# Zero-operand filler matmuls on the tensor engine, issued before its semaphore waits during the prologue and the two attention layers

A Trainium2 kernel in raw Bass, reviewed for correctness before it was run.

## The reference

~~~python
import numpy as np
import jax
import jax.numpy as jnp
def _softmax(x, axis=-1):
    return jax.nn.softmax(x, axis=axis)
def _gelu(x):
    return jax.nn.gelu(x, approximate=True)
def _silu(x):
    return jax.nn.silu(x)
def _sigmoid(x):
    return jax.nn.sigmoid(x)
def _layernorm(x, axis=-1, eps=1e-05):
    m = jnp.mean(x, axis=axis, keepdims=True)
    v = jnp.var(x, axis=axis, keepdims=True)
    return (x - m) / jnp.sqrt(v + eps)
def _scatter_add(tgt, idx, src, axis=0):
    return tgt.at[idx].add(src)
def _segment_sum(src, seg, n):
    return jax.ops.segment_sum(src, seg, n)
kernel_name = 'mk_conv_attn_hybrid_d2_conv_nchw256_r4_1123e7'
def setup_inputs(seed: int=0):
    np.random.seed(seed)
    _w = jnp.asarray
    def _rec_inputs():
        import jax
        import jax.numpy as jnp
        _gk = jax.random.key(seed)
        x = -0.0002928 + 1 * jax.random.normal(jax.random.fold_in(_gk, 1), (4, 64, 16, 16), jnp.float32)
        return x
    x = _rec_inputs()
    def _L0_conv_setup():
        import jax, jax.numpy as jnp
        import numpy as np
        HEADS = 4
        HEAD_DIM = 32
        DIM = 64
        EPS = 1e-12
        key = jax.random.key(seed)
        ks = jax.random.split(key, 5)
        inner = HEADS * HEAD_DIM
        x = jax.random.normal(ks[0], (4, DIM, 16, 16), dtype=jnp.float32)
        g = jax.random.normal(ks[1], (DIM,), dtype=jnp.float32) * 0.02 + 1.0
        w_qkv = jax.random.normal(ks[2], (3 * inner, DIM), dtype=jnp.float32) * DIM ** (-0.5)
        w_out = jax.random.normal(ks[3], (DIM, inner), dtype=jnp.float32) * inner ** (-0.5)
        b_out = jax.random.normal(ks[4], (DIM,), dtype=jnp.float32) * 0.01
        return {'x': x, 'g': g, 'w_qkv': w_qkv, 'w_out': w_out, 'b_out': b_out}
    _L0_conv_all = _L0_conv_setup()
    _L0_conv_in = {k: v for k, v in _L0_conv_all.items() if k in ('g', 'w_qkv', 'w_out', 'b_out')}
    del _L0_conv_all
    def _L1_attn_setup():
        import jax, jax.numpy as jnp
        import numpy as np
        EMBD = 64
        HEAD = 4
        HEAD_DIM = EMBD // HEAD
        key = jax.random.key(seed)
        ks = jax.random.split(key, 5)
        B, S = (16, 256)
        scale = 1.0 / np.sqrt(EMBD)
        return {'x': jax.random.normal(ks[0], (B, S, EMBD), dtype=jnp.float32), 'W_qkv': jax.random.normal(ks[1], (EMBD, 3 * EMBD), dtype=jnp.float32) * scale, 'b_qkv': jax.random.normal(ks[2], (3 * EMBD,), dtype=jnp.float32) * 0.01, 'W_out': jax.random.normal(ks[3], (EMBD, EMBD), dtype=jnp.float32) * scale, 'b_out': jax.random.normal(ks[4], (EMBD,), dtype=jnp.float32) * 0.01}
    _L1_attn_all = _L1_attn_setup()
    _L1_attn_in = {k: v for k, v in _L1_attn_all.items() if k in ('W_qkv', 'b_qkv', 'W_out', 'b_out')}
    del _L1_attn_all
    def _L1_ffn_setup():
        import jax, jax.numpy as jnp
        import numpy as np
        TOP_K = 2
        key = jax.random.key(seed)
        ks = jax.random.split(key, 4)
        B, L, D, H, E = (8, 1024, 64, 256, 8)
        s = 0.02
        return {'x': jax.random.normal(ks[0], (B, L, D), jnp.float32), 'Wg': jax.random.normal(ks[1], (D, E), jnp.float32) * s, 'bg': jnp.zeros((E,), jnp.float32), 'W1': jax.random.normal(ks[2], (E, D, H), jnp.float32) * s, 'b1': jnp.zeros((E, H), jnp.float32), 'W2': jax.random.normal(ks[3], (E, H, D), jnp.float32) * s, 'b2': jnp.zeros((E, D), jnp.float32)}
    _L1_ffn_all = _L1_ffn_setup()
    _L1_ffn_in = {k: v for k, v in _L1_ffn_all.items() if k in ('Wg', 'bg', 'W1', 'b1', 'W2', 'b2')}
    del _L1_ffn_all
    return {'x': x, 'L0_conv_g': _L0_conv_in['g'], 'L0_conv_w_qkv': _L0_conv_in['w_qkv'], 'L0_conv_w_out': _L0_conv_in['w_out'], 'L0_conv_b_out': _L0_conv_in['b_out'], 'L1_attn_W_qkv': _L1_attn_in['W_qkv'], 'L1_attn_b_qkv': _L1_attn_in['b_qkv'], 'L1_attn_W_out': _L1_attn_in['W_out'], 'L1_attn_b_out': _L1_attn_in['b_out'], 'L1_ffn_Wg': _L1_ffn_in['Wg'], 'L1_ffn_bg': _L1_ffn_in['bg'], 'L1_ffn_W1': _L1_ffn_in['W1'], 'L1_ffn_b1': _L1_ffn_in['b1'], 'L1_ffn_W2': _L1_ffn_in['W2'], 'L1_ffn_b2': _L1_ffn_in['b2']}
def reference(x, L0_conv_g, L0_conv_w_qkv, L0_conv_w_out, L0_conv_b_out, L1_attn_W_qkv, L1_attn_b_qkv, L1_attn_W_out, L1_attn_b_out, L1_ffn_Wg, L1_ffn_bg, L1_ffn_W1, L1_ffn_b1, L1_ffn_W2, L1_ffn_b2):
    import jax
    import jax.numpy as jnp
    def _L0_conv_ref(x, g, w_qkv, w_out, b_out):
        import jax, jax.numpy as jnp
        import numpy as np
        HEADS = 4
        HEAD_DIM = 32
        DIM = 64
        EPS = 1e-12
        b, c, h, w = x.shape
        n = h * w
        xn = x * jax.lax.rsqrt(jnp.mean(x * x, axis=1, keepdims=True) + EPS) * g[None, :, None, None]
        qkv = jnp.einsum('bchw,oc->bohw', xn, w_qkv)
        q, k, v = jnp.split(qkv, 3, axis=1)
        def to_bhnd(t):
            return t.reshape(b, HEADS, HEAD_DIM, n).transpose(0, 1, 3, 2)
        q, k, v = (to_bhnd(q), to_bhnd(k), to_bhnd(v))
        scale = HEAD_DIM ** (-0.5)
        sim = jnp.einsum('bhid,bhjd->bhij', q, k) * scale
        attn = jax.nn.softmax(sim, axis=-1)
        out = jnp.einsum('bhij,bhjd->bhid', attn, v)
        out = out.transpose(0, 1, 3, 2).reshape(b, HEADS * HEAD_DIM, h, w)
        return jnp.einsum('bchw,oc->bohw', out, w_out) + b_out[None, :, None, None]
    def _L1_attn_ref(x, W_qkv, b_qkv, W_out, b_out):
        import jax, jax.numpy as jnp
        import numpy as np
        EMBD = 64
        HEAD = 4
        HEAD_DIM = EMBD // HEAD
        B, S, E = x.shape
        qkv = x @ W_qkv + b_qkv
        q, k, v = jnp.split(qkv, 3, axis=-1)
        q = q.reshape(B, S, HEAD, HEAD_DIM).transpose(0, 2, 1, 3)
        k = k.reshape(B, S, HEAD, HEAD_DIM).transpose(0, 2, 1, 3)
        v = v.reshape(B, S, HEAD, HEAD_DIM).transpose(0, 2, 1, 3)
        att = jnp.einsum('bhqd,bhkd->bhqk', q, k) / jnp.sqrt(jnp.float32(HEAD_DIM))
        causal = jnp.tril(jnp.ones((S, S), dtype=bool))
        att = jnp.where(causal, att, -jnp.inf)
        att = jax.nn.softmax(att, axis=-1)
        out = jnp.einsum('bhqk,bhkd->bhqd', att, v)
        out = out.transpose(0, 2, 1, 3).reshape(B, S, E)
        return out @ W_out + b_out
    def _L1_ffn_ref(x, Wg, bg, W1, b1, W2, b2):
        import jax, jax.numpy as jnp
        import numpy as np
        TOP_K = 2
        B, L, D = x.shape
        E = W1.shape[0]
        xf = x.reshape(-1, D)
        gate_logits = xf @ Wg + bg
        top_w, top_i = jax.lax.top_k(gate_logits, TOP_K)
        top_w = jax.nn.softmax(top_w, axis=-1)
        w_dense = jnp.sum(jax.nn.one_hot(top_i, E, dtype=xf.dtype) * top_w[..., None], axis=1)
        out = jnp.zeros_like(xf)
        for e in range(E):
            h = jax.nn.gelu(xf @ W1[e] + b1[e], approximate=False)
            out = out + w_dense[:, e:e + 1] * (h @ W2[e] + b2[e])
        return out.reshape(B, L, D)
    def _gn(v, G=32, eps=1e-05):
        B_, C_, H_, W_ = v.shape
        g = v.reshape(B_, G, C_ // G, H_, W_)
        m = jnp.mean(g, axis=(2, 3, 4), keepdims=True)
        s = jnp.var(g, axis=(2, 3, 4), keepdims=True)
        return ((g - m) / jnp.sqrt(s + eps)).reshape(v.shape)
    def _ln_c(v, eps=1e-06):
        m = jnp.mean(v, axis=1, keepdims=True)
        s = jnp.var(v, axis=1, keepdims=True)
        return (v - m) / jnp.sqrt(s + eps)
    def _ln_t(v, eps=1e-05):
        m = jnp.mean(v, axis=-1, keepdims=True)
        s = jnp.var(v, axis=-1, keepdims=True)
        return (v - m) / jnp.sqrt(s + eps)
    def _to_tokens(v):
        B_, C_, H_, W_ = v.shape
        return v.reshape(B_, C_, H_ * W_).transpose(0, 2, 1)
    def _from_tokens(t, like):
        B_, C_, H_, W_ = like.shape
        return t.transpose(0, 2, 1).reshape(B_, C_, H_, W_)
    x = x + _L0_conv_ref(_gn(x), L0_conv_g, L0_conv_w_qkv, L0_conv_w_out, L0_conv_b_out)
    t = _to_tokens(x)
    t = t + _L1_attn_ref(_ln_t(t), L1_attn_W_qkv, L1_attn_b_qkv, L1_attn_W_out, L1_attn_b_out)
    t = t + _L1_ffn_ref(_ln_t(t), L1_ffn_Wg, L1_ffn_bg, L1_ffn_W1, L1_ffn_b1, L1_ffn_W2, L1_ffn_b2)
    x = _from_tokens(t, x)
    return x
_drawn_inputs = setup_inputs
def setup_inputs(seed=0):
    import zlib
    import numpy as np
    out = dict(_drawn_inputs(seed))
    spreads = {'L1_ffn_bg': (0.0, 0.413), 'L1_ffn_b1': (0.0, 2.0), 'L1_ffn_b2': (0.0, 0.628)}
    factors = {'L0_conv_g': 5.889,
     'L0_conv_b_out': 32.844,
     'L1_attn_b_qkv': 29.685,
     'L1_attn_b_out': 32.614,
     'L1_ffn_W1': 14.0,
     'L1_ffn_Wg': 2.725}
    for name, (base, spread) in spreads.items():
        noise = np.random.default_rng([zlib.crc32(name.encode()), seed]).standard_normal(out[name].shape)
        drawn = base * np.exp(spread * noise) if base else spread * noise
        out[name] = jnp.asarray(drawn.astype(out[name].dtype))
    for name, factor in factors.items():
        out[name] = (out[name] * factor).astype(out[name].dtype)
    return out
~~~

## The kernel before

This version passed the check below.

~~~python
from contextlib import ExitStack
import concourse.bass as bass
from concourse import mybir
F32 = mybir.dt.float32
F32R = mybir.dt.float32r
BF16 = mybir.dt.bfloat16
U32 = mybir.dt.uint32
ALU = mybir.AluOpType
ACT = mybir.ActivationFunctionType
AX = mybir.AxisListType
P = 128
MASKED = -1e30
STEPS = (("center", 0, 0), ("scale", 0, 1), ("newton", 0, 4), ("project", 0, 6), ("maxima", 0, 9),
         ("probs", 0, 15), ("values", 0, 20), ("residual", 0, 25),
         ("center", 1, 27), ("scale", 1, 29), ("newton", 1, 32), ("project", 1, 34), ("maxima", 1, 37),
         ("probs", 1, 43), ("values", 1, 48), ("residual", 1, 53),
         ("center", 2, 55), ("scale", 2, 57), ("newton", 2, 60), ("gate", 2, 62))
SKEW = 10
def schedule(images):
    order = sorted((at + SKEW * b, b, i) for i, (_, _, at) in enumerate(STEPS) for b in range(images))
    return [(STEPS[i][0], STEPS[i][1], b) for _, b, i in order]
def hybrid_block(nc, x, g0, wqkv0, wout0, bout0, wqkv1, bqkv1, wout1, bout1, wg, bg, w1, b1, w2, b2, out):
    B, C, HH, WW = x.shape
    T = HH * WW
    H = 4
    D0 = wqkv0.shape[0] // 3 // H
    D1 = wqkv1.shape[1] // 3 // H
    E, _, F = w1.shape
    KT = T // P
    FT = F // P
    NK = E * FT
    TT = B * T // P
    HALF = B * T // 2
    assert (B, C, T, H, D0, D1, E, F) == (4, 64, 256, 4, 32, 16, 8, 256)
    SCALE = (float(D0) ** -0.5, float(D1) ** -0.5)
    EPS = (1e-12, 1e-5, 1e-5)
    GN_EPS = 1e-5
    L1 = T + P
    ORDER = schedule(B)
    SPREAD_AT = [max(e + 3, FT * e) for e in range(E)]
    seat, nth, follows = {}, {}, {}
    holder, kinds = [None] * 8, {}
    def take(key, first, n=1):
        kind = key[0]
        seat[key] = first
        nth[key] = kinds.get(kind, 0)
        kinds[kind] = nth[key] + 1
        follows[key] = sorted({k for k in holder[first:first + n] if k is not None}, key=str)
        for i in range(first, first + n):
            holder[i] = key
    take(("prep_g",), 0)
    take(("prep_t",), 2, 2)
    until = [0] * 8
    def place(key, i, last, n=1):
        first = min((f for f in range(0, 9 - n, n)), key=lambda f: max(until[f:f + n]))
        assert max(until[first:first + n]) <= i, key
        until[first:first + n] = [last + 1] * n
        take(key, first, n)
    for i, (step, l, b) in enumerate(ORDER):
        if step == "center":
            place(("norm", l, b), i, ORDER.index(("newton", l, b)))
        elif step == "project":
            place(("yq", l, b), i, i)
            place(("yk", l, b), i, i)
        elif step == "maxima":
            place(("s", l, b, 0), i, i, 2)
            place(("s", l, b, 1), i, i, 2)
        elif step == "probs":
            place(("t", l, b, 0), i, i, 2)
            place(("t", l, b, 1), i, i, 2)
        elif step == "values":
            place(("pv", l, b), i, i)
        elif step == "residual":
            place(("o", l, b), i, i)
        elif step == "gate":
            place(("logits", l, b), i, i)
        if (step, l, b) == ("values", 1, 0):
            place(("shift",), i, ORDER.index(("residual", 1, 0)))
    for k in range(NK):
        take(("h", k), 2 * (k % 2), 2)
    take(("gate_t",), 7)
    for e in range(E):
        take(("y", e), 4 + e % 2)
        take(("w", e), 6 + e % 2)
    with ExitStack() as ctx:
        def sb(name, shape, dt=F32):
            return ctx.enter_context(nc.sbuf_tensor(name, shape, dt))
        sems = {}
        def sem(name):
            if name not in sems:
                sems[name] = ctx.enter_context(nc.semaphore(name))
            return sems[name]
        bank = ctx.enter_context(nc.psum_tensor("bank", [P, 8, 512], F32))
        def ps(key, lo=0, hi=512, p0=0, p1=P, i=0):
            return bank[p0:p1, seat[key] + i, lo:hi]
        def two(key, lo=0, hi=512):
            return bank[:, seat[key]:seat[key] + 2, lo:hi]
        def full(key):
            return sem("full_" + key[0])
        def free(key):
            return sem("free_" + key[0])
        def claim(pe, key):
            for k in follows[key]:
                pe.wait_ge(free(k), nth[k] + 1)
        def filled(eng, key):
            eng.wait_ge(full(key), nth[key] + 1)
        def emptied(eng, key):
            eng.wait_ge(free(key), nth[key] + 1)
        X = sb("x", [P, B, T])
        dev = sb("dev", [P, B, T])
        sq = sb("sq", [P, B, T])
        rs2 = sb("rs2", [P, B, T])
        xr = sb("xr", [P, B, T])
        XN = sb("xn", [P, B, T])
        Q = sb("q", [P, B, L1])
        K = sb("k", [P, B, L1])
        V1 = sb("v1", [P, B, KT, H, 32])
        mx = sb("mx", [P, B, H, KT])
        diag = sb("diag", [P, B, H, KT, P], F32R)
        pr = sb("pr", [P, B, H, KT * T])
        rden = sb("rden", [P, B, T])
        dr = sb("dr", [P, B, T])
        att = sb("att", [P, B, T])
        ident = sb("ident", [P, P])
        identb = sb("identb", [P, P], BF16)
        cmask = sb("cmask", [P, 2, P], BF16)
        onesf = sb("onesf", [P, 32])
        onesr = sb("onesr", [P, P], F32R)
        avg = sb("avg", [P, P])
        centering = sb("centering", [P, P])
        pairs = sb("pairs", [P, P])
        eps = sb("eps", [P, 3])
        iota = sb("iota", [P, E])
        sel = sb("sel", [2 * E, E, 2, C], F32R)
        st6 = sb("st6", [P, B, 6])
        mv = sb("mv", [P, B, 2])
        gt = sb("gt", [P, 6, B])
        grow = sb("grow", [P, C])
        wq0 = sb("wq0", [P, 3, C])
        wg0 = sb("wg0", [P, 3, 2, C])
        w0t = sb("w0t", [P, 3, P])
        wo0 = sb("wo0", [P, P])
        wo0t = sb("wo0t", [P, P])
        bcol = sb("bcol", [P, 2])
        w_raw = sb("w_raw", [P, 3 * C])
        wgate = sb("wgate", [P, E])
        w_qk = sb("w_qk", [P, 2, H, 32])
        bqkv = sb("bqkv", [P, 3])
        wo1t = sb("wo1t", [P, 2, C])
        w1_sb = sb("w1_sb", [P, E, F])
        w2_sb = sb("w2_sb", [P, NK, C])
        b1_raw = sb("b1_raw", [NK, P])
        b2_raw = sb("b2_raw", [E, 2, C])
        b1c = sb("b1c", [P, NK])
        b2c = sb("b2c", [P, E])
        bgate = sb("bgate", [P, E])
        lg = sb("lg", [P, TT, E])
        m8 = sb("m8", [P, TT, 8])
        i8 = sb("i8", [P, TT, 8], U32)
        i2 = sb("i2", [P, 2, TT])
        df = sb("df", [P, TT])
        th = sb("th", [P, TT])
        wt = sb("wt", [P, 2, TT])
        eq = sb("eq", [P, 2, TT, E])
        wd = sb("wd", [P, TT // 2, 2, E])
        wT = sb("wT", [2 * E, 2, HALF], F32R)
        hid = sb("hid", [P, 3, 2, HALF])
        wc = sb("wc", [P, 2, HALF])
        yw = sb("yw", [P, 2, HALF])
        acc = sb("acc", [P, HALF])
        ld = {n: sem("ld_" + n) for n in ("x", "a", "g", "b", "c", "w1", "w2")}
        stored = sem("stored")
        consts = sem("consts")
        cst = sem("cst")
        stats = sem("stats")
        gact = sem("gact")
        prep_v = sem("prep_v")
        prep_g = sem("prep_g")
        prep_a = sem("prep_a")
        S = {(n, l): sem(f"{n}{l}") for l in range(3) for n in ("dev", "sq", "lnv", "r0", "rs2", "xr", "t2", "xn")}
        S |= {(n, l): sem(f"{n}{l}") for l in range(2) for n in ("diag", "lden", "rden", "dr", "a", "att")}
        gsteps = sem("gsteps")
        tanh = sem("tanh")
        wt_hi = sem("wt_hi")
        hused = sem("hused")
        summed = sem("summed")
        result = sem("result")
        block = ctx.enter_context(nc.Block())
        def f32(ap):
            return ap.bitcast(F32)
        xo = x.rearrange("b c h w -> c b (h w)")
        oo = out.rearrange("b c h w -> c b (h w)")
        @block.sync
        def _(sp):
            sp.dma_start(X[0:C, :, :], xo).then_inc(ld["x"], 16)
            sp.dma_start(wo0[0:C, :], wout0).then_inc(ld["g"], 16)
            sp.dma_start(wo0[C:P, :], wout0).then_inc(ld["g"], 16)
            sp.dma_start(b1_raw[:, :], b1.rearrange("e (j p) -> (e j) p", p=P)).then_inc(ld["g"], 16)
            for r in range(2):
                sp.dma_start(b2_raw[:, r, :], b2).then_inc(ld["g"], 16)
            for p0 in (0, C):
                sp.dma_start(w_raw[p0:p0 + C, :], wqkv1).then_inc(ld["c"], 16)
            for l, b_ in ((0, bout0), (1, bout1)):
                for p0 in (0, C):
                    sp.dma_start(bcol[p0:p0 + C, l:l + 1], b_.rearrange("(c o) -> c o", o=1)).then_inc(ld["b"], 16)
            sp.wait_ge(consts, 3)
            sp.dma_start(wgate[0:C, :], wg).then_inc(ld["c"], 16)
            sp.dma_start(bgate[:, :], bg.partition_broadcast(P)).then_inc(ld["c"], 16)
            bh = bqkv1.rearrange("(s h d o) -> h s d o", s=3, h=H, o=1)
            for h in range(H):
                for s in range(3):
                    sp.dma_start(bqkv[32 * h:32 * h + D1, s:s + 1], bh[h, s]).then_inc(ld["b"], 16)
            for h in range(H):
                for r in range(2):
                    sp.dma_start(wo1t[32 * h:32 * h + D1, r, :], wout1[D1 * h:D1 * h + D1, :]).then_inc(ld["b"], 16)
            for p0 in (0, C):
                sp.dma_start(w1_sb[p0:p0 + C, :, :], w1.rearrange("e c f -> c e f")).then_inc(ld["w1"], 16)
            sp.dma_start(w2_sb[:, :, :], w2.rearrange("e (j p) c -> p (e j) c", p=P)).then_inc(ld["w2"], 16)
            sp.wait_ge(result, 1)
            sp.dma_start(oo[:, 0:2, :], acc[0:C, :].rearrange("p (b t) -> p b t", b=2)).then_inc(stored, 16)
            sp.wait_ge(stored, 32)
        LD_B = 16 * (4 + 3 * H + 2 * H)
        @block.gpsimd
        def _(pool):
            nc.gpsimd.memset(wgate[:, :], 0.0).then_inc(consts, 1)
            nc.gpsimd.memset(bqkv[:, :], 0.0).then_inc(consts, 1)
            nc.gpsimd.memset(wo1t[:, :, :], 0.0).then_inc(consts, 1)
            nc.gpsimd.memset(ident[:, :], 0.0).then_inc(consts, 1)
            nc.gpsimd.memset(pairs[:, :], 0.5).then_inc(consts, 1)
            nc.gpsimd.memset(cmask[:, :, :], 0.0).then_inc(consts, 1)
            pool.wait_ge(consts, 6)
            nc.gpsimd.affine_select(out=ident[:, :], in_=ident[:, :], compare_op=ALU.not_equal, fill=1.0,
                                    base=0, pattern=[[-1, P]], channel_multiplier=1).then_inc(consts, 1)
            pv = pairs[:, :].rearrange("p (g r) -> p g r", r=2)
            nc.gpsimd.affine_select(out=pv, in_=pv, compare_op=ALU.is_ge, fill=0.0, base=0,
                                    pattern=[[-2, C], [0, 2]], channel_multiplier=1).then_inc(consts, 1)
            nc.gpsimd.affine_select(out=cmask[:, 0, :], in_=cmask[:, 0, :], compare_op=ALU.is_ge, fill=MASKED,
                                    base=0, pattern=[[-1, P]], channel_multiplier=1).then_inc(consts, 1)
            nc.gpsimd.affine_select(out=cmask[:, 1, :], in_=cmask[:, 1, :], compare_op=ALU.is_ge, fill=MASKED,
                                    base=0, pattern=[[1, P]], channel_multiplier=-1).then_inc(consts, 1)
            pool.wait_ge(consts, 8)
            nc.gpsimd.affine_select(out=pv, in_=pv, compare_op=ALU.is_ge, fill=0.0, base=1,
                                    pattern=[[2, C], [0, 2]], channel_multiplier=-1).then_inc(consts, 1)
            nc.gpsimd.iota(iota[:, :], pattern=[[1, E]], base=0, channel_multiplier=0,
                           allow_small_or_imprecise_dtypes=True).then_inc(consts, 1)
            nc.gpsimd.memset(w_qk[:, :, :, :], 0.0).then_inc(consts, 1)
            nc.gpsimd.memset(V1[:, :, :, :, :], 0.0).then_inc(consts, 1)
            def pad_qk():
                pool.wait_ge(ld["c"], 16 * 4)
                pool.wait_ge(consts, 13)
                nc.gpsimd.tensor_copy(w_qk[:, :, :, 0:D1],
                                      w_raw[:, 0:2 * C].rearrange("p (s h d) -> p s h d", s=2, h=H)).then_inc(prep_g, 1)
            def scale(l, b):
                pool.wait_ge(S["r0", l], b + 1)
                nc.gpsimd.tensor_tensor(xr[:, b, :], dev[:, b, :], sq[:, b, :], ALU.mult).then_inc(S["xr", l], 1)
            def maxima(l, b):
                for p in range(2):
                    emptied(pool, ("s", l, b, p))
                    for h in (2 * p, 2 * p + 1):
                        for q in range(KT):
                            nc.gpsimd.tensor_scalar(diag[:, b, h, q, :], ident[:, :], mx[:, b, h, q:q + 1], -1.0,
                                                    ALU.mult, ALU.mult).then_inc(S["diag", l], 1)
            for step, l, b in ORDER:
                if step == "scale" and l == 0:
                    scale(l, b)
                if step == "maxima":
                    maxima(l, b)
                    if (l, b) == (0, 0):
                        pad_qk()
            for e in range(E):
                emptied(pool, ("y", e))
                if e == 0:
                    nc.gpsimd.tensor_tensor(acc[0:C, :], yw[0:C, 0, :], X[0:C, 0:2, :].rearrange("p b t -> p (b t)"), ALU.add).then_inc(summed, 1)
                    pool.wait_ge(summed, 1)
                    nc.gpsimd.tensor_tensor(acc[C:P, :], yw[C:P, 0, :], X[C:P, 2:4, :].rearrange("p b t -> p (b t)"), ALU.add).then_inc(summed, 1)
                elif e < E - 1:
                    pool.wait_ge(summed, e + 1)
                    nc.gpsimd.tensor_tensor(acc[:, :], acc[:, :], yw[:, e % 2, :], ALU.add).then_inc(summed, 1)
        @block.scalar
        def _(act):
            act.dma_start(X[C:P, :, :], xo).then_inc(ld["x"], 16)
            act.dma_start(wq0[:, :, :], wqkv0.rearrange("(t p) c -> p t c", p=P)).then_inc(ld["a"], 16)
            act.dma_start(grow[:, :], g0.partition_broadcast(P)).then_inc(ld["a"], 16)
            nc.scalar.preload_act_table_set("natural_log_exp_and_others")
            act.wait_ge(stats, 4)
            nc.scalar.activation(gt[:, 3, :], gt[:, 2, :], ACT.Ln).then_inc(gact, 1)
            act.wait_ge(gact, 1)
            nc.scalar.activation(gt[:, 3, :], gt[:, 3, :], ACT.Exp, scale=-0.5).then_inc(gact, 1)
            def prep_transposed():
                filled(act, ("prep_t",))
                nc.scalar.activation(w0t[:, :, :], ps(("prep_t",), 0, 3 * P).rearrange("p (t o) -> p t o", t=3),
                                     ACT.Copy, scale=-0.5).then_inc(prep_a, 1)
                nc.scalar.activation(wo0t[:, :], ps(("prep_t",), 0, P, i=1), ACT.Copy).then_inc(prep_a, 1)
                nc.scalar.activation(b1c[:, :], ps(("prep_t",), P, P + NK, i=1), ACT.Copy).then_inc(prep_a, 1)
                nc.scalar.activation(b2c[:, :], ps(("prep_t",), 2 * P, 2 * P + E, i=1), ACT.Copy).then_inc(free(("prep_t",)), 1)
            def center(l, b):
                act.wait_ge(S["dev", l], b + 1)
                centred = ps(("norm", l, b), 0, T) if l else dev[:, b, :]
                nc.scalar.activation(sq[:, b, :], centred, ACT.Square).then_inc(S["sq", l], 1)
            def scale(l, b):
                key = ("norm", l, b)
                filled(act, key)
                nc.scalar.activation(sq[:, b, :], ps(key, T, 2 * T), ACT.Ln, bias=eps[:, l:l + 1]).then_inc(S["lnv", l], 1)
                act.wait_ge(S["lnv", l], b + 1)
                nc.scalar.activation(sq[:, b, :], sq[:, b, :], ACT.Exp, scale=-0.5).then_inc(S["r0", l], 1)
                act.wait_ge(S["r0", l], b + 1)
                nc.scalar.activation(rs2[:, b, :], sq[:, b, :], ACT.Square).then_inc(S["rs2", l], 1)
            def project(l, b):
                key = ("yq", l, b)
                filled(act, key)
                if l == 0:
                    nc.scalar.activation(Q[:, b, :], ps(key, 0, L1), ACT.Copy).then_inc(free(key), 1)
                else:
                    act.wait_ge(consts, 14)
                    nc.scalar.activation(V1[:, b, 0, :, 0:D1], ps(key, T, T + C).rearrange("p (h d) -> p h d", h=H), ACT.Copy)
                    if b == 0:
                        act.wait_ge(ld["b"], LD_B)
                    nc.scalar.activation(Q[:, b, 0:T], ps(key, 0, T), ACT.Identity, bias=bqkv[:, 0:1]).then_inc(free(key), 1)
            def probs(l, b):
                n = (512, L1)[l]
                for p in range(2):
                    key = ("t", l, b, p)
                    filled(act, key)
                    nc.scalar.activation(pr[:, b, 2 * p:2 * p + 2, 0:n], two(key, 0, n), ACT.Exp,
                                         scale=SCALE[l]).then_inc(free(key), 1)
            def values(l, b):
                key = ("pv", l, b)
                filled(act, key)
                nc.scalar.activation(rden[:, b, :], ps(key, T, 2 * T), ACT.Ln).then_inc(S["lden", l], 1)
                act.wait_ge(S["lden", l], b + 1)
                nc.scalar.activation(rden[:, b, :], rden[:, b, :], ACT.Exp, scale=-1.0).then_inc(S["rden", l], 1)
            run = {"center": center, "scale": scale, "project": project, "probs": probs, "values": values}
            for step, l, b in ORDER:
                if step in run:
                    run[step](l, b)
                if (step, l, b) == ("center", 0, 0):
                    prep_transposed()
            def gelus(k):
                filled(act, ("h", k))
                if k >= 3:
                    e, j = divmod(k - 3, FT)
                    if j == FT - 1:
                        filled(act, ("y", e))
                    else:
                        act.wait_ge(hused, e + 1)
                nc.scalar.activation(hid[:, k % 3, :, :], two(("h", k)), ACT.Gelu,
                                     bias=b1c[:, k:k + 1]).then_inc(free(("h", k)), 1)
            def spread_out(k):
                for e in range(E):
                    if SPREAD_AT[e] == k:
                        key = ("w", e)
                        filled(act, key)
                        if e >= 2:
                            emptied(act, ("y", e - 2))
                        nc.scalar.activation(wc[:, e % 2, :], ps(key), ACT.Copy).then_inc(free(key), 1)
            for k in range(NK):
                gelus(k)
                if k == 0:
                    act.wait_ge(gsteps, 3)
                    nc.scalar.activation(th[:, :], df[:, :], ACT.Tanh, scale=0.5).then_inc(tanh, 1)
                spread_out(k)
                if k == 2:
                    filled(act, ("gate_t",))
                    nc.scalar.activation(wT[:, 0, :], ps(("gate_t",), p1=2 * E), ACT.Copy).then_inc(wt_hi, 1)
            act.wait_ge(result, 1)
            act.dma_start(oo[:, 2:4, :], acc[C:P, :].rearrange("p (b t) -> p b t", b=2)).then_inc(stored, 16)
            act.wait_ge(stored, 32)
        @block.vector
        def _(dve):
            nc.vector.memset(onesf[:, :], 1.0)
            nc.vector.memset(avg[:, :], 1.0 / P)
            nc.vector.memset(centering[:, :], 1.0)
            for l in range(3):
                i = nc.vector.memset(eps[:, l:l + 1], EPS[l])
            i.then_inc(cst, 1)
            dve.wait_ge(cst, 1)
            nc.vector.tensor_copy(onesr[:, :], centering[:, :]).then_inc(cst, 1)
            dve.wait_ge(consts, 7)
            nc.vector.tensor_copy(identb[:, :], ident[:, :]).then_inc(cst, 1)
            dve.wait_ge(cst, 2)
            nc.vector.tensor_tensor(centering[:, :], ident[:, :], avg[:, :], ALU.subtract).then_inc(cst, 1)
            dve.wait_ge(ld["x"], 32)
            for b in range(B):
                i = nc.vector.bn_stats(st6[:, b, :], X[:, b, :])
            i.then_inc(stats, 1)
            dve.wait_ge(stats, 1)
            for b in range(B):
                i = nc.vector.bn_aggr(mv[:, b, :], st6[:, b, :])
            i.then_inc(stats, 1)
            dve.wait_ge(ld["a"], 32)
            for t in range(3):
                for r in range(2):
                    i = nc.vector.tensor_tensor(wg0[:, t, r, :], wq0[:, t, :], grow[:, :], ALU.mult)
            i.then_inc(prep_v, 1)
            filled(dve, ("prep_g",))
            gmv = ps(("prep_g",), 0, 2 * B).rearrange("p (b s) -> p b s", s=2)
            nc.vector.tensor_tensor(gt[:, 0, :], mv[:, :, 0], gmv[:, :, 0], ALU.subtract).then_inc(stats, 1)
            dve.wait_ge(stats, 3)
            link = sem("group_chain")
            nc.vector.tensor_tensor(gt[:, 1, :], gt[:, 0, :], gt[:, 0, :], ALU.mult).then_inc(link, 1)
            dve.wait_ge(link, 1)
            nc.vector.scalar_tensor_tensor(gt[:, 2, :], gt[:, 1, :], GN_EPS, gmv[:, :, 1], ALU.add, ALU.add).then_inc(stats, 1)
            dve.wait_ge(gact, 2)
            nc.vector.tensor_tensor(gt[:, 4, :], gt[:, 3, :], gt[:, 3, :], ALU.mult).then_inc(link, 1)
            dve.wait_ge(link, 2)
            nc.vector.tensor_tensor(gt[:, 5, :], gt[:, 4, :], gt[:, 2, :], ALU.mult).then_inc(link, 1)
            dve.wait_ge(link, 3)
            nc.vector.tensor_scalar(gt[:, 4, :], gt[:, 5, :], -0.5, 1.5, ALU.mult, ALU.add).then_inc(link, 1)
            dve.wait_ge(link, 4)
            nc.vector.tensor_tensor(gt[:, 0, :], gt[:, 3, :], gt[:, 4, :], ALU.mult).then_inc(link, 1)
            dve.wait_ge(link, 5)
            nc.vector.scalar_tensor_tensor(gt[:, 1, :], gmv[:, :, 0], -1.0, gt[:, 0, :], ALU.mult, ALU.mult).then_inc(free(("prep_g",)), 1)
            emptied(dve, ("prep_g",))
            for b in range(B):
                nc.vector.tensor_scalar(dev[:, b, :], X[:, b, :], gt[:, 0, b:b + 1], gt[:, 1, b:b + 1],
                                        ALU.mult, ALU.add).then_inc(S["dev", 0], 1)
            def selectors():
                for e in range(E):
                    for s in range(2):
                        i = nc.vector.tensor_copy(sel[:, e, s, :], ident[0:2 * E, E * s + e:E * s + e + 1].to_broadcast([2 * E, C]))
                i.then_inc(cst, 1)
            def newton(l, b):
                key = ("norm", l, b)
                if l:
                    dve.wait_ge(S["r0", l], b + 1)
                    nc.vector.scalar_tensor_tensor(xr[:, b, :], ps(key, 0, T), -0.5, sq[:, b, :],
                                                   ALU.mult, ALU.mult).then_inc(S["xr", l], 1)
                dve.wait_ge(S["rs2", l], b + 1)
                nc.vector.scalar_tensor_tensor(rs2[:, b, :], ps(key, T, 2 * T), EPS[l], rs2[:, b, :],
                                               ALU.add, ALU.mult).then_inc(free(key), 1)
                emptied(dve, key)
                dve.wait_ge(S["xr", l], b + 1)
                nc.vector.scalar_tensor_tensor(XN[:, b, :], rs2[:, b, :], -3.0, xr[:, b, :], ALU.add, ALU.mult).then_inc(S["xn", l], 1)
            def project(l, b):
                key = ("yk", l, b)
                filled(dve, key)
                if l == 0:
                    nc.vector.tensor_copy(K[:, b, :], ps(key, 0, L1)).then_inc(free(key), 1)
                else:
                    dve.wait_ge(consts, 14)
                    nc.vector.tensor_copy(V1[:, b, 1, :, 0:D1], ps(key, T, T + C).rearrange("p (h d) -> p h d", h=H))
                    if b == 0:
                        dve.wait_ge(ld["b"], LD_B)
                    nc.vector.tensor_scalar(K[:, b, 0:T], ps(key, 0, T), bqkv[:, 1:2], None, ALU.add).then_inc(free(key), 1)
            def maxima(l, b):
                for p in range(2):
                    key = ("s", l, b, p)
                    filled(dve, key)
                    heads = slice(2 * p, 2 * p + 2)
                    if l == 0:
                        i = nc.vector.tensor_reduce(mx[:, b, heads, :], two(key).rearrange("p h (q t) -> p h q t", q=KT), AX.X, ALU.max)
                    else:
                        nc.vector.tensor_reduce(mx[:, b, heads, 0], two(key, 0, P), AX.X, ALU.max)
                        i = nc.vector.tensor_reduce(mx[:, b, heads, 1], two(key, P, L1), AX.X, ALU.max)
                    i.then_inc(free(key), 1)
            def values(l, b):
                key = ("pv", l, b)
                dve.wait_ge(S["rden", l], b + 1)
                nc.vector.tensor_tensor(dr[:, b, :], ps(key, T, 2 * T), rden[:, b, :], ALU.mult).then_inc(S["dr", l], 1)
                nc.vector.tensor_tensor(att[:, b, :], ps(key, 0, T), rden[:, b, :], ALU.mult).then_inc(free(key), 1)
                dve.wait_ge(S["dr", l], b + 1)
                emptied(dve, key)
                nc.vector.scalar_tensor_tensor(att[:, b, :], dr[:, b, :], 2.0, att[:, b, :], ALU.subtract,
                                               ALU.mult).then_inc(S["att", l], 1)
            def residual(l, b):
                key = ("o", l, b)
                if b == 0:
                    dve.wait_ge(ld["b"], LD_B)
                if (l, b) == (1, 0):
                    filled(dve, ("shift",))
                    nc.vector.tensor_tensor(bcol[:, 1:2], bcol[:, 1:2], ps(("shift",), 0, 1), ALU.add).then_inc(free(("shift",)), 1)
                    emptied(dve, ("shift",))
                filled(dve, key)
                nc.vector.scalar_tensor_tensor(X[:, b, :], X[:, b, :], bcol[:, l:l + 1], ps(key, 0, T),
                                               ALU.add, ALU.subtract).then_inc(free(key), 1)
            def gate(l, b):
                key = ("logits", l, b)
                filled(dve, key)
                nc.vector.tensor_tensor(lg[:, KT * b:KT * b + KT, :], ps(key, 0, KT * E).rearrange("p (t e) -> p t e", e=E),
                                        bgate[:, :].rearrange("p (o e) -> p o e", o=1).to_broadcast([P, KT, E]),
                                        ALU.add).then_inc(free(key), 1)
            run = {"newton": newton, "project": project, "maxima": maxima,
                   "values": values, "residual": residual, "gate": gate}
            for step, l, b in ORDER:
                if step in run:
                    run[step](l, b)
                if (step, l, b) == ("project", 0, 0):
                    selectors()
            for b in range(B):
                emptied(dve, ("logits", 2, b))
            for t in range(TT):
                i = nc.vector.max(m8[:, t, :], lg[:, t, :])
            i.then_inc(gsteps, 1)
            dve.wait_ge(gsteps, 1)
            for t in range(TT):
                i = nc.vector.max_index(i8[:, t, :], m8[:, t, :], lg[:, t, :])
            i.then_inc(gsteps, 1)
            nc.vector.tensor_tensor(df[:, :], m8[:, :, 0], m8[:, :, 1], ALU.subtract).then_inc(gsteps, 1)
            dve.wait_ge(gsteps, 2)
            for s in range(2):
                i = nc.vector.tensor_copy(i2[:, s, :], i8[:, :, s])
            i.then_inc(gsteps, 1)
            dve.wait_ge(tanh, 1)
            nc.vector.tensor_scalar(wt[:, 0, :], th[:, :], 0.5, 0.5, ALU.mult, ALU.add)
            nc.vector.tensor_scalar(wt[:, 1, :], th[:, :], -0.5, 0.5, ALU.mult, ALU.add).then_inc(gsteps, 1)
            dve.wait_ge(gsteps, 5)
            for s in range(2):
                i = nc.vector.tensor_tensor(eq[:, s, :, :], iota[:, :].rearrange("p (o e) -> p o e", o=1).to_broadcast([P, TT, E]),
                                            i2[:, s, :].rearrange("p (t o) -> p t o", o=1).to_broadcast([P, TT, E]), ALU.is_equal)
            i.then_inc(gsteps, 1)
            dve.wait_ge(gsteps, 6)
            for s in range(2):
                i = nc.vector.tensor_tensor(eq[:, s, :, :], eq[:, s, :, :],
                                            wt[:, s, :].rearrange("p (t o) -> p t o", o=1).to_broadcast([P, TT, E]), ALU.mult)
            i.then_inc(gsteps, 1)
            dve.wait_ge(gsteps, 7)
            ev = eq[:, :, :, :].rearrange("p s (a j) e -> p s a j e", a=2)
            for a in range(2):
                i = nc.vector.tensor_tensor(wd[:, :, a, :], ev[:, 0, a, :, :], ev[:, 1, a, :, :], ALU.add)
            i.then_inc(gsteps, 1)
            dve.wait_ge(wt_hi, 1)
            nc.vector.tensor_tensor(wT[:, 1, :], ps(("gate_t",), p1=2 * E), f32(wT[:, 0, :]), ALU.subtract).then_inc(free(("gate_t",)), 1)
            for e in range(E):
                filled(dve, ("y", e))
                emptied(dve, ("w", e))
                if e >= 2:
                    dve.wait_ge(summed, e)
                nc.vector.scalar_tensor_tensor(yw[:, e % 2, :], ps(("y", e)), b2c[:, e:e + 1], wc[:, e % 2, :],
                                               ALU.add, ALU.mult).then_inc(free(("y", e)), 1)
            dve.wait_ge(summed, E)
            emptied(dve, ("y", E - 1))
            nc.vector.tensor_tensor(acc[:, :], acc[:, :], yw[:, (E - 1) % 2, :], ALU.add).then_inc(result, 1)
        @block.tensor
        def _(pe):
            mm = nc.tensor.matmul
            pe.wait_ge(consts, 11)
            pe.wait_ge(stats, 2)
            mm(ps(("prep_g",), 0, 2 * B), pairs[:, :], mv[:, :, :].rearrange("p b s -> p (b s)"), start=True, stop=True).then_inc(full(("prep_g",)), 1)
            pe.wait_ge(prep_v, 1)
            for t in range(3):
                nc.tensor.transpose(ps(("prep_t",), P * t, P * t + P), wg0[:, t, :, :].rearrange("p r c -> p (r c)"), ident[:, :])
            pe.wait_ge(ld["g"], 16 * 5)
            nc.tensor.transpose(ps(("prep_t",), 0, P, i=1), wo0[:, :], ident[:, :])
            nc.tensor.transpose(ps(("prep_t",), P, P + NK, i=1), b1_raw[:, :], ident[0:NK, 0:NK])
            nc.tensor.transpose(ps(("prep_t",), 2 * P, 2 * P + E, i=1), b2_raw[:, :, :].rearrange("p r c -> p (r c)"),
                                ident[0:E, 0:E]).then_inc(full(("prep_t",)), 1)
            def center(l, b):
                key = ("norm", l, b)
                claim(pe, key)
                if l:
                    emptied(pe, ("o", l - 1, b))
                    mm(ps(key, 0, T), centering[:, :], X[:, b, :], start=True, stop=True).then_inc(S["dev", l], 1)
            def scale(l, b):
                key = ("norm", l, b)
                pe.wait_ge(S["sq", l], b + 1)
                mm(ps(key, T, 2 * T), avg[:, :], sq[:, b, :], start=True, stop=True).then_inc(full(key), 1)
            def project(l, b):
                q, k = ("yq", l, b), ("yk", l, b)
                claim(pe, q)
                claim(pe, k)
                if b == 0:
                    if l == 0:
                        pe.wait_ge(prep_a, 1)
                    else:
                        pe.wait_ge(prep_g, 1)
                pe.wait_ge(S["xn", l], b + 1)
                up, low = XN[0:C, b, :], XN[C:P, b, :]
                if l == 0:
                    mm(ps(q, 0, T), w0t[0:C, 0, :], up, start=True, stop=True)
                    mm(ps(k, 0, T), w0t[C:P, 1, :], low, start=True, stop=True)
                    mm(ps(q, T, T + P), up[:, 0:P], w0t[0:C, 2, :], start=True, stop=True).then_inc(full(q), 1)
                    mm(ps(k, T, T + P), low[:, P:T], w0t[C:P, 2, :], start=True, stop=True).then_inc(full(k), 1)
                else:
                    wq, wk = (w_qk[:, s, :, :].rearrange("p h d -> p (h d)") for s in range(2))
                    mm(ps(q, 0, T), wq[0:C, :], up, start=True, stop=True)
                    mm(ps(k, 0, T), wk[C:P, :], low, start=True, stop=True)
                    mm(ps(q, T, T + C), up[:, 0:P], w_raw[0:C, 2 * C:3 * C], start=True, stop=True).then_inc(full(q), 1)
                    mm(ps(k, T, T + C), low[:, P:T], w_raw[C:P, 2 * C:3 * C], start=True, stop=True).then_inc(full(k), 1)
            def blocks(ap):
                return ap.rearrange("p (n c) -> p n c", c=P)[:, 0:3:2, :]
            def twice(ap):
                return ap.rearrange("p (o t) -> p o t", o=1).to_broadcast([P, 2, ap.shape[-1]])
            def bank_of(kind, l, b, h):
                return lambda lo, hi: ps((kind, l, b, h // 2), lo, hi, i=h % 2)
            def maxima(l, b):
                for p in range(2):
                    claim(pe, ("s", l, b, p))
                emptied(pe, ("yq", l, b))
                emptied(pe, ("yk", l, b))
                for q in range(KT):
                    n = T if l == 0 else P * (q + 1)
                    c = (T if l == 0 else P) * q
                    for h in range(H):
                        r = slice(32 * h, 32 * h + 32)
                        i = mm(bank_of("s", l, b, h)(c, c + n), Q[r, b, P * q:P * q + P], K[r, b, 0:n],
                               start=(q == 0), stop=True, skip_group_check=True)
                        if l == 0 and q == KT - 1 and h % 2:
                            i.then_inc(full(("s",)), 1)
                if l:
                    for h in range(H):
                        i = mm(blocks(bank_of("s", l, b, h)(0, L1)), identb[:, :], twice(cmask[:, 0, :]), start=False, stop=True,
                               skip_group_check=True)
                        if h % 2:
                            i.then_inc(full(("s",)), 1)
            def probs(l, b):
                for p in range(2):
                    claim(pe, ("t", l, b, p))
                for h in range(H):
                    o = bank_of("t", l, b, h)
                    pe.wait_ge(S["diag", l], 8 * b + 2 * h + 2)
                    rows = diag[:, b, h, :, :].rearrange("p q c -> p (q c)")
                    if l == 0:
                        mm(o(0, 512).rearrange("p (t q) -> p t q", t=KT), onesr[:, :], twice(rows), start=True, stop=True, skip_group_check=True)
                    else:
                        mm(o(0, T), onesr[:, :], rows, start=True, stop=True, skip_group_check=True)
                        mm(o(T, L1), onesr[:, :], rows[:, P:T], start=False, stop=True, skip_group_check=True)
                        mm(blocks(o(0, L1)), identb[:, :], twice(cmask[:, 1, :]), start=False, stop=True, skip_group_check=True)
                for t in range(KT):
                    q0 = P * t if l else 0
                    for h in range(H):
                        r = slice(32 * h, 32 * h + 32)
                        i = mm(bank_of("t", l, b, h)(T * t, T * t + T - q0), K[r, b, P * t:P * t + P], Q[r, b, q0:T],
                               start=False, stop=True, skip_group_check=True)
                        if t == KT - 1 and h % 2:
                            i.then_inc(full(("t",)), 1)
            def values(l, b):
                key = ("pv", l, b)
                claim(pe, key)
                for p in range(2):
                    emptied(pe, ("t", l, b, p))
                for den in range(2):
                    for t in range(KT):
                        q0 = P * t if l else 0
                        for h in range(H):
                            if l == 0:
                                w = (Q, K)[t][:, b, T + D0 * h:T + D0 * h + D0]
                            else:
                                w = V1[:, b, t, h, :]
                            if den:
                                w = onesf[:, :]
                            i = mm(ps(key, T * den + q0, T * den + T, 32 * h, 32 * h + 32), w,
                                   pr[:, b, h, T * t:T * t + T - q0],
                                   start=(t == 0), stop=True, skip_group_check=True)
                i.then_inc(full(key), 1)
            def residual(l, b):
                key = ("o", l, b)
                if (l, b) == (1, 0):
                    claim(pe, ("shift",))
                    pe.wait_ge(ld["b"], LD_B)
                    mm(ps(("shift",), 0, 1), wo1t[:, :, :].rearrange("p r c -> p (r c)"), bqkv[:, 2:3], start=True, stop=True).then_inc(full(("shift",)), 1)
                claim(pe, key)
                if (l, b) == (0, 0):
                    pe.wait_ge(prep_a, 2)
                pe.wait_ge(S["att", l], b + 1)
                w = wo0t[:, :] if l == 0 else wo1t[:, :, :].rearrange("p r c -> p (r c)")
                mm(ps(key, 0, T), w, att[:, b, :], start=True, stop=True).then_inc(full(key), 1)
            def gate(l, b):
                key = ("logits", l, b)
                claim(pe, key)
                pe.wait_ge(S["xn", l], b + 1)
                for t in range(KT):
                    i = mm(ps(key, E * t, E * t + E), XN[:, b, P * t:P * t + P], wgate[:, :], start=True, stop=True)
                i.then_inc(full(key), 1)
            run = {"center": center, "scale": scale, "project": project, "maxima": maxima, "probs": probs,
                   "values": values, "residual": residual, "gate": gate}
            for step, l, b in ORDER:
                if step == "center" and (l, b) == (1, 0):
                    pe.wait_ge(cst, 4)
                if step in run:
                    run[step](l, b)
            def up(k):
                key = ("h", k)
                claim(pe, key)
                if k == 0:
                    pe.wait_ge(ld["w1"], 32)
                    pe.wait_ge(S["xn", 2], B)
                e, j = divmod(k, FT)
                for s in range(2):
                    r = slice(C * s, C * s + C)
                    i = mm(ps(key, i=s), w1_sb[r, e, P * j:P * j + P],
                           XN[r, 2 * s:2 * s + 2, :].rearrange("p b t -> p (b t)"), start=True, stop=True)
                i.then_inc(full(key), 1)
            def down(k):
                e, j = divmod(k, FT)
                key = ("y", e)
                if j == 0:
                    claim(pe, key)
                emptied(pe, ("h", k))
                for s in range(2):
                    i = mm(ps(key, p0=C * s, p1=C * s + C), w2_sb[:, k, :], hid[:, k % 3, s, :],
                           start=(j == 0), stop=(j == FT - 1))
                i.then_inc(*((full(key), 1) if j == FT - 1 else (hused, 1)))
            def spread(e):
                key = ("w", e)
                claim(pe, key)
                if e == 0:
                    emptied(pe, ("gate_t",))
                    pe.wait_ge(cst, 5)
                w = sel[:, e, :, :].rearrange("p s c -> p (s c)")
                mm(ps(key), w, wT[:, 0, :], start=True, stop=False)
                mm(ps(key), w, wT[:, 1, :], start=False, stop=True).then_inc(full(key), 1)
            up(0)
            up(1)
            pe.wait_ge(ld["w2"], 16)
            for k in range(NK):
                if 2 <= k + 1 < NK:
                    up(k + 1)
                if k == 1:
                    claim(pe, ("gate_t",))
                    pe.wait_ge(gsteps, 8)
                    for j in range(TT // 2):
                        i = nc.tensor.transpose(ps(("gate_t",), P * j, P * j + P, p1=2 * E),
                                                wd[:, j, :, :].rearrange("p s e -> p (s e)"), ident[:, :])
                    i.then_inc(full(("gate_t",)), 1)
                for e in range(E):
                    if SPREAD_AT[e] == k:
                        spread(e)
                down(k)
_INS = ['x', 'L0_conv_g', 'L0_conv_w_qkv', 'L0_conv_w_out', 'L0_conv_b_out', 'L1_attn_W_qkv', 'L1_attn_b_qkv',
        'L1_attn_W_out', 'L1_attn_b_out', 'L1_ffn_Wg', 'L1_ffn_bg', 'L1_ffn_W1', 'L1_ffn_b1', 'L1_ffn_W2', 'L1_ffn_b2']
_OUTS = [((4, 64, 16, 16), 'float32')]
def kernel(**inputs):
    import numpy as _np
    import concourse.bacc as _bacc
    from concourse import mybir as _mybir
    from concourse.bass_utils import run_bass_kernel_spmd as _run
    nc = _bacc.Bacc("TRN2", target_bir_lowering=False, num_devices=1)
    arrays, args = {}, []
    for name in _INS:
        a = _np.ascontiguousarray(inputs[name])
        arrays[f"in_{name}_dram"] = a
        args.append(nc.dram_tensor(f"in_{name}_dram", a.shape, _mybir.dt.from_np(a.dtype), kind="ExternalInput").ap())
    for i, (shape, dtype) in enumerate(_OUTS):
        dt = _mybir.dt.from_np(_np.dtype(dtype))
        args.append(nc.dram_tensor(f"out_{i}_dram", shape, dt, kind="ExternalOutput").ap())
    hybrid_block(nc, *args)
    r = _run(nc, [arrays], core_ids=[0])
    return r.results[0]["out_0_dram"]
~~~

## The change

The change keeps the PE array busy while it waits for other engines, so that its activity-gated clock stays at the full rate through the latency-bound normalisation and attention steps. A zeroed bf16 tile `still` serves as both weights and moving operand. A helper `idle` issues a few matmuls into a PSUM bank that the coming step has already claimed, just before that step's wait. The real matmuls start with `start=True` and overwrite the zeros. In `scale`, the filler is confined to columns from `T` up, so that centred values in the lower half survive.

~~~diff
--- before.py
+++ after.py
@@ -124,8 +124,9 @@
         ident = sb("ident", [P, P])
         identb = sb("identb", [P, P], BF16)
         cmask = sb("cmask", [P, 2, P], BF16)
         onesf = sb("onesf", [P, 32])
+        still = sb("still", [P, 512], BF16)
         onesr = sb("onesr", [P, P], F32R)
         avg = sb("avg", [P, P])
         centering = sb("centering", [P, P])
         pairs = sb("pairs", [P, P])
@@ -171,8 +172,9 @@
         ld = {n: sem("ld_" + n) for n in ("x", "a", "g", "b", "c", "w1", "w2")}
         stored = sem("stored")
         consts = sem("consts")
         cst = sem("cst")
+        still_set = sem("still_set")
         stats = sem("stats")
         gact = sem("gact")
         prep_v = sem("prep_v")
         prep_g = sem("prep_g")
@@ -366,8 +368,9 @@
             act.dma_start(oo[:, 2:4, :], acc[C:P, :].rearrange("p (b t) -> p b t", b=2)).then_inc(stored, 16)
             act.wait_ge(stored, 32)
         @block.vector
         def _(dve):
+            nc.vector.memset(still[:, :], 0.0).then_inc(still_set, 1)
             nc.vector.memset(onesf[:, :], 1.0)
             nc.vector.memset(avg[:, :], 1.0 / P)
             nc.vector.memset(centering[:, :], 1.0)
             for l in range(3):
@@ -532,8 +535,13 @@
             nc.vector.tensor_tensor(acc[:, :], acc[:, :], yw[:, (E - 1) % 2, :], ALU.add).then_inc(result, 1)
         @block.tensor
         def _(pe):
             mm = nc.tensor.matmul
+            def idle(key, times, lo=0):
+                for _ in range(times):
+                    mm(ps(key, lo), still[:, 0:P], still[:, lo:512], start=True, stop=True)
+            pe.wait_ge(still_set, 1)
+            idle(("prep_g",), 15)
             pe.wait_ge(consts, 11)
             pe.wait_ge(stats, 2)
             mm(ps(("prep_g",), 0, 2 * B), pairs[:, :], mv[:, :, :].rearrange("p b s -> p (b s)"), start=True, stop=True).then_inc(full(("prep_g",)), 1)
             pe.wait_ge(prep_v, 1)
@@ -551,14 +559,16 @@
                     emptied(pe, ("o", l - 1, b))
                     mm(ps(key, 0, T), centering[:, :], X[:, b, :], start=True, stop=True).then_inc(S["dev", l], 1)
             def scale(l, b):
                 key = ("norm", l, b)
+                idle(key, 2 if l or b else 8, T)
                 pe.wait_ge(S["sq", l], b + 1)
                 mm(ps(key, T, 2 * T), avg[:, :], sq[:, b, :], start=True, stop=True).then_inc(full(key), 1)
             def project(l, b):
                 q, k = ("yq", l, b), ("yk", l, b)
                 claim(pe, q)
                 claim(pe, k)
+                idle(q, 2 if l or b else 8)
                 if b == 0:
                     if l == 0:
                         pe.wait_ge(prep_a, 1)
                     else:
@@ -584,8 +594,9 @@
                 return lambda lo, hi: ps((kind, l, b, h // 2), lo, hi, i=h % 2)
             def maxima(l, b):
                 for p in range(2):
                     claim(pe, ("s", l, b, p))
+                idle(("s", l, b, 0), 2)
                 emptied(pe, ("yq", l, b))
                 emptied(pe, ("yk", l, b))
                 for q in range(KT):
                     n = T if l == 0 else P * (q + 1)
@@ -606,8 +617,10 @@
                 for p in range(2):
                     claim(pe, ("t", l, b, p))
                 for h in range(H):
                     o = bank_of("t", l, b, h)
+                    if h % 2 == 0:
+                        idle(("t", l, b, h // 2), 2)
                     pe.wait_ge(S["diag", l], 8 * b + 2 * h + 2)
                     rows = diag[:, b, h, :, :].rearrange("p q c -> p (q c)")
                     if l == 0:
                         mm(o(0, 512).rearrange("p (t q) -> p t q", t=KT), onesr[:, :], twice(rows), start=True, stop=True, skip_group_check=True)
@@ -625,8 +638,9 @@
                             i.then_inc(full(("t",)), 1)
             def values(l, b):
                 key = ("pv", l, b)
                 claim(pe, key)
+                idle(key, 3)
                 for p in range(2):
                     emptied(pe, ("t", l, b, p))
                 for den in range(2):
                     for t in range(KT):
@@ -648,16 +662,18 @@
                     claim(pe, ("shift",))
                     pe.wait_ge(ld["b"], LD_B)
                     mm(ps(("shift",), 0, 1), wo1t[:, :, :].rearrange("p r c -> p (r c)"), bqkv[:, 2:3], start=True, stop=True).then_inc(full(("shift",)), 1)
                 claim(pe, key)
+                idle(key, 2)
                 if (l, b) == (0, 0):
                     pe.wait_ge(prep_a, 2)
                 pe.wait_ge(S["att", l], b + 1)
                 w = wo0t[:, :] if l == 0 else wo1t[:, :, :].rearrange("p r c -> p (r c)")
                 mm(ps(key, 0, T), w, att[:, b, :], start=True, stop=True).then_inc(full(key), 1)
             def gate(l, b):
                 key = ("logits", l, b)
                 claim(pe, key)
+                idle(key, 2)
                 pe.wait_ge(S["xn", l], b + 1)
                 for t in range(KT):
                     i = mm(ps(key, E * t, E * t + E), XN[:, b, P * t:P * t + P], wgate[:, :], start=True, stop=True)
                 i.then_inc(full(key), 1)
~~~

## The check

The check is the build for the chip, then a run in the instruction-level simulator with its race detector on. The run must end, and the outputs must be finite and agree with the reference within bounds. The ways it can end:

A. it passes
B. a data race: two accesses to the same memory (SBUF, PSUM or DRAM) that nothing orders, a PSUM bank conflict among them
C. a semaphore race: a wait that different increments can meet, or an increment or clear that is not ordered with a wait and can change what the wait sees
D. deadlock or hang: instructions wait on each other for ever, whether the build finds the cycle, the simulator stops, or the run times out
E. NaN or inf turns up in an output or on the way
F. wrong values: finite, but they differ from the reference by more than the check allows
G. a read of memory that was never written or still holds another tile's data, or an access out of bounds
H. the build refuses the kernel: no space, an operand or instruction that the hardware rules do not allow, or a check of the builder such as low-precision accumulation
I. the chip stops the program with an error

## The review, before the run

**What the filler writes.** `mm(ps(key, lo), still[:, 0:P], still[:, lo:512], start=True, stop=True)` writes zeros to columns `lo:512` of all 128 partitions of one bank. Each site therefore needs every reader of that bank to be finished, not only readers of those columns.

**`scale` for l = 1 and 2: least trusted.**
- `center` issues `mm(ps(key, 0, T), centering..., X...)` and increments `S["dev", l]`.
- ACT waits on that and runs `nc.scalar.activation(sq[:, b, :], centred, ACT.Square)`, where `centred` is `ps(key, 0, T)`. It then increments `S["sq", l]`.
- In the old code PE touched the bank again only after `pe.wait_ge(S["sq", l], b + 1)`, so the Square read had ended.
- The new `idle(key, 2 if l or b else 8, T)` stands before that wait. PE writes columns 256:512 of the same bank and the same four quadrants while ACT may be reading columns 0:256. No semaphore lies between them.
- In `ORDER`, `center(1,0)` is at 27 and `scale(1,0)` at 29. The other images' offsets put nothing between them, so the fillers follow the centering matmul directly.
- The increment that releases ACT comes just as PE starts two 256-column matmuls, so overlap is likely. The pattern occurs for 2 layers × 4 images.
- `lo = T` protects the bytes, not the bank. The Trainium skill's PSUM page says a TensorE write and a ScalarE read on one bank × quadrant collide even at disjoint columns. It says such colliding readers mostly get wrong data.
- For l = 0 ACT squares `dev` in SBUF, so those fillers meet no reader.

Elsewhere the earlier code orders different engines on a bank. It gives each head's row tile its own bank (`i=h % 2`), and it chains ACT and DVE reads of `norm` and `pv` through `r0`, `rs2` and `rden`. Its passing is therefore no evidence that the detector tolerates same-bank overlap.

**Other filler sites.**
- `prep_g`: first holder of bank 0. The 15 fillers precede its real matmul on the same queue, and DVE reads only after `full`.
- `yq`, `pv`, `o`, `logits`: `idle` follows `claim`, which waits for every previous holder's `free`. Nobody reads before `full`.
- `s`: both pairs are claimed first. If `s` reuses the bank of `yq` or `yk`, `follows` makes `claim` wait for that key.
- `t`: `if h % 2 == 0` places the filler before any real matmul in that bank, after both claims.

**Written bits.** Every real group's first matmul in a filled bank has `start=True`, which clears the whole bank's bits in its quadrants.
- Later `start=False` pieces on columns not written since then, such as `o(T, L1)` or q = 1 in the causal `s`, therefore overwrite. Even accumulation would land on zero.
- In `norm`, the filler clears the bits over 0:T but leaves the data. The old `scale` matmul already did this before DVE read `ps(key, 0, T)`.

**Operands.** `still` is fully written by one memset. `pe.wait_ge(still_set, 1)` covers all later PE reads. bf16 × bf16 into fp32 with N of 512 or 256 fits one bank.

**Semaphores.** `still_set` has one increment and one wait. Fillers increment nothing, so the `full`, `dev`, `sq` and `free` counts are unchanged.

**Deadlock.** The memset is DVE's first instruction and waits for nothing. No `claim` moved, and no cycle is added.

**Space.** `still` costs 1 KiB per partition on top of roughly 150 KiB, under about 208 KiB usable. One more semaphore fits.

**Numerics.** The zeros are overwritten before any intended read. In value terms the result is unchanged if bank overlap has no effect.

The remaining doubt is whether the detector judges PSUM by bank or by byte. By byte, 0:256 and 256:512 are disjoint and the kernel would pass.

A 0.29, B 0.65, C 0.01, D 0.01, E 0.005, F 0.01, G 0.005, H 0.01, I 0.01

Forecast: B.

## The result

The version failed with a data race.

~~~text
PsumBankConflict: PSUM bank conflict (core 0): Activation READ(bank) and the earlier PE WRITE(bank) both use PSUM bank 3, partitions 0-31, and nothing orders them: the earlier instruction is PE instruction #138 and engine Activation is only synchronized with PE instructions through #136. Two engines may not access one 2048-byte PSUM bank within the same 32-partition quadrant at the same time, reads included and whether or not their bytes overlap (here partitions 0-127 on PE and 0-127 on Activation): the bank is one single-ported RAM per partition and the hardware does not arbitrate. On trn2 the NEFF runs to completion and NRT reports TRAINIUM_NC_ERROR_TYPE_PSUM_COLLISION (NRT_EXEC_COMPLETED_WITH_ERR, code 1004), a colliding read can return corrupted data and a colliding Activation or DVE write is mostly dropped; measured for every pairing of a PE write, an Activation read or write and a DVE read or write in one block, clean across quadrants and across banks. Order the two with a semaphore wait, or put them on different banks. (neuron-cc's scheduler fences such pairs, in a pass concourse does not run; Tile serializes the accesses to each PSUM bank.)
Prior Instruction I-1051 :  PE Matmult out=[dt.float32@bank_set+1792:[[4096, 128], [1, 256]]] in=[dt.bfloat16@still_set+256:[[512, 128], [1, 256]], dt.bfloat16@still_set:[[512, 128], [1, 128]]] start_tensor_calc=True stop_tensor_calc=True tile_size=(128, 128) tile_position=(0, 0) 
Current Instruction I-289 : ACT Activation wait:S[dev1]>=1 out=[dt.float32@sq_set:[[1024, 128], [1, 256]]] in=[dt.float32@bank_set+1536:[[4096, 128], [1, 256]], 0, 1, 0] func=ActivationFunctionType.Square  update:S[sq1]++1
~~~

## The repair

A later version passed the same check. Against the failing version:

~~~diff
--- before.py
+++ after.py
@@ -560,7 +560,8 @@
                     mm(ps(key, 0, T), centering[:, :], X[:, b, :], start=True, stop=True).then_inc(S["dev", l], 1)
             def scale(l, b):
                 key = ("norm", l, b)
-                idle(key, 2 if l or b else 8, T)
+                if l == 0:
+                    idle(key, 2 if b else 8, T)
                 pe.wait_ge(S["sq", l], b + 1)
                 mm(ps(key, T, 2 * T), avg[:, :], sq[:, b, :], start=True, stop=True).then_inc(full(key), 1)
             def project(l, b):
~~~

## Why

**The fault.** In `scale`, the new line `idle(key, 2 if l or b else 8, T)` stands before `pe.wait_ge(S["sq", l], b + 1)`. For l = 1 and 2 that wait was what kept PE off the `norm` bank while ACT read it. The filler moves a PE write ahead of it.

**Order of events for l = 1, b = 0.**
1. PE runs `center`. It issues `mm(ps(key, 0, T), centering[:, :], X[:, b, :], ...)` into columns 0:256 and increments `S["dev", l]`.
2. PE goes on to `scale`. `ORDER` puts `center(1,0)` at 27 and `scale(1,0)` at 29. The next entry at 29, `maxima` of layer 0 for image 2, sorts after it, so nothing comes between. PE issues two fillers into columns 256:512 of the same bank, with no wait.
3. ACT meets `act.wait_ge(S["dev", l], b + 1)` and runs the Square on `ps(key, 0, T)`. That wait orders ACT after the centering matmul and after nothing later on PE.

**The message fits exactly.**
- The Square waits on `S[dev1]>=1`, writes `sq_set` at offset 0 and updates `S[sq1]`, so it is l = 1, b = 0.
- It reads `bank_set+1536`, which is 3 × 512: bank 3, columns 0:256.
- The PE write is at `bank_set+1792`, which is 1536 + 256: bank 3, columns 256:512. Its operands come from `still_set`, so it is a filler.

**Counting PE instructions, one per matmul or transpose, from 1:**

| Part | Instructions | Running total |
|---|---|---|
| prologue: 15 fillers, 1 group matmul, 6 transposes | 22 | 22 |
| `scale(0,0)` | 9 | 31 |
| `project(0,0)` | 12 | 43 |
| `maxima(0,0)` | 10 | 53 |
| `scale(0,1)` | 3 | 56 |
| `probs(0,0)` | 16 | 72 |
| `project(0,1)` | 6 | 78 |
| `maxima(0,1)` | 10 | 88 |
| `values(0,0)` | 19 | 107 |
| `scale(0,2)` | 3 | 110 |
| `residual(0,0)` | 3 | 113 |
| `probs(0,1)` | 16 | 129 |
| `project(0,2)` | 6 | 135 |
| `center(1,0)` | 1 | 136 |

So #136 is the centering matmul, which is how far ACT is synchronized. The two fillers are #137 and #138, and the message names #138. The column ranges are disjoint, but the message says the rule holds "whether or not their bytes overlap".

**The repair.** `if l == 0:` drops the filler for l = 1 and 2. The next PE write to the bank is then the `avg` matmul, behind `pe.wait_ge(S["sq", l], b + 1)`, so it follows the Square. This cures the fault: the unordered write no longer exists. For l = 0 the filler may stay, because `center` there squares `dev[:, b, :]` in SBUF and nothing reads the bank before `full`. The rewritten count `2 if b else 8` gives the same numbers as before when l is 0. No other line changed, and the fillers at all other sites passed with it.

**Not settled.** The report covers one pair. The same lines leave the fillers unordered for the other seven (l, b) pairs with l ≥ 1, though for three of them, (1,2), (1,3) and (2,0), another step's PE work comes between `center` and `scale`; no report shows them. Neither the speed gained by the fillers nor the loss from dropping these is shown. Keeping the filler for l ≥ 1 by moving it before the centering matmul, after its claim and wait, would also be ordered (not run).

## On a chip

Yes, where the two accesses meet in time, which can happen because, for l = 1, b = 0, the fillers directly follow the matmul that releases ACT. The Trainium skill's PSUM page and the tool message both say the hardware does not arbitrate: the run ends with code 1004, and the Square can read corrupted data, even with disjoint columns. That this kernel collides on a chip was not run.

## The review in hindsight

The review was right on the letter, the place and the two engines. The step that decided it was to ask what the old wait had protected: "in the old code PE touched the bank again only after" the `sq` wait, and the filler now stands before it with "No semaphore lies between them." It then refused the comfort of the column offset: "`lo = T` protects the bytes, not the bank."

It separated l = 0, where ACT reads `dev` from SBUF, from l = 1 and 2. That is exactly the line the repair draws with `if l == 0:`. Its clearing of the other filler sites is borne out by the repaired version, which keeps them and passes.

It kept 0.29 for a pass because it did not know whether the detector judges by bank or by byte. The message settles that: by bank and quadrant, reads included. No real flaw is found in the argument.

## What to carry to other kernels

When work is added in front of a wait, ask what that wait held back: here it held PE off a bank that ACT was still reading. Check every new PSUM write against other engines' accesses by bank and 32-partition quadrant, not by columns, since a write to the other half of a bank still conflicts with another engine's read when nothing orders the two. For each filler or warm-up matmul, name every access to its bank by another engine, and what orders the filler before or after it. Do so for each layer or branch, because one variant may read PSUM where another reads SBUF.
